# A change to a kernel

A Trainium2 kernel in raw Bass. Each change is traced through the code before it is run; then its result is given, and at the end why.

## The inputs

The reference program's inputs, by name, type and shape:

~~~text
r_dense_features: float32 [512, 128]
ids: int32 [512, 26]
tbl_0: float32 [12500, 128]
tbl_1: float32 [125000, 128]
tbl_2: float32 [12500, 128]
tbl_3: float32 [12500, 128]
tbl_4: float32 [12500, 128]
tbl_5: float32 [1250, 128]
tbl_6: float32 [1000, 128]
tbl_7: float32 [12500, 128]
tbl_8: float32 [1250, 128]
tbl_9: float32 [12500, 128]
tbl_10: float32 [1000, 128]
tbl_11: float32 [1000, 128]
tbl_12: float32 [1000, 128]
tbl_13: float32 [12500, 128]
tbl_14: float32 [1250, 128]
tbl_15: float32 [12500, 128]
tbl_16: float32 [1250, 128]
tbl_17: float32 [12500, 128]
tbl_18: float32 [1000, 128]
tbl_19: float32 [1000, 128]
tbl_20: float32 [1000, 128]
tbl_21: float32 [1000, 128]
tbl_22: float32 [1000, 128]
tbl_23: float32 [1000, 128]
tbl_24: float32 [1000, 128]
tbl_25: float32 [1000, 128]
W_top1: float32 [607, 512]
b_top1: float32 [512]
W_top2: float32 [512, 256]
b_top2: float32 [256]
W_top3: float32 [256, 1]
~~~

## The kernel

This version passes the check below.

~~~python
from contextlib import ExitStack
import concourse.bass as bass
from concourse import mybir
F32 = mybir.dt.float32
BF16 = mybir.dt.bfloat16
I32 = mybir.dt.int32
I16 = mybir.dt.int16
ALU = mybir.AluOpType
ACT = mybir.ActivationFunctionType
P = 128
BATCH = 512
EMB = 128
TABLES = 26
FEATS = TABLES + 1
SLOTS = 32
TILES = BATCH // P
QUADS = P // SLOTS
GROUPS = P // QUADS
PICKED = 8
GATHERED = TABLES - PICKED
PICK_ROWS = 1000
EMB_TILES = 3
COL_RING = 4
RING = 3
CHUNKS = 8
PR = PICK_ROWS // CHUNKS
PR16 = PR // 16 * 16
TURN = 4
TURNS = [(f, min(f + TURN, GATHERED + 1)) for f in range(0, GATHERED + 1, TURN)]
NT = len(TURNS)
RB = 3
BLOCKS = FEATS // RB
BLOCK_LEN = [FEATS - 1 - RB * k for k in range(BLOCKS)]
BLOCK_AT = [RB * sum(BLOCK_LEN[:k]) for k in range(BLOCKS)]
PAIRS = BLOCK_AT[-1] + RB * BLOCK_LEN[-1]
KC = -(-PAIRS // P)
H1 = 512
H2 = 256
N1 = H1 // P
N2 = H2 // P
GRAM_HALF = GROUPS // 2
PICK_TURNS = [0, 1, 2, 3, 4, 5, 7, 8]
TILE_TURNS = [
    {"gram0": 10, "gram1": 10, "rows": 11, "cols": 12, "layer1": 12, "layer2": 12},
    {"gram0": 12, "gram1": 13, "rows": 14, "cols": 15, "layer1": 15, "layer2": 15},
    {"gram0": 15, "gram1": 16, "rows": 17, "cols": 18, "layer1": 19, "layer2": 19},
    {"gram0": 20, "gram1": 20, "rows": 20, "cols": 20, "layer1": 20, "layer2": 20},
]
def dlrm_program(nc, dense, ids_rows, ids_cols, tables, w1, w2, small, out):
    with ExitStack() as ctx:
        def sb(name, shape, dt):
            return ctx.enter_context(nc.sbuf_tensor(name, shape, dt))
        def bank(name):
            return ctx.enter_context(nc.psum_tensor(name, [P, 512], F32))
        def sem(name):
            return ctx.enter_context(nc.semaphore(name))
        row_ids = sb("row_ids", [P, TILES, TABLES], I32)
        col_ids = sb("col_ids", [P, COL_RING, BATCH], I32)
        col_ids16 = sb("col_ids16", [P, COL_RING, BATCH], I16)
        chunk_row = sb("chunk_row", [P, CHUNKS], I32)
        chunk_rows = sb("chunk_rows", [P, CHUNKS, BATCH], I16)
        dense_sb = sb("dense_sb", [P, TILES, EMB], F32)
        emb = sb("emb", [P, EMB_TILES, GATHERED, EMB], F32)
        embT = sb("embT", [P, BATCH, SLOTS], F32)
        denseT = sb("denseT", [P, BATCH], F32)
        ident = sb("ident", [P, P], F32)
        ones = sb("ones", [P, P], F32)
        table = sb("table", [P, RING, CHUNKS, EMB], F32)
        rest = sb("rest", [P, 2, CHUNKS, EMB], F32)
        last_part = sb("last_part", [P, 2, CHUNKS, EMB], BF16)
        one_hot = sb("one_hot", [P, 2, CHUNKS, BATCH], BF16)
        dots = sb("dots", [P, 2, FEATS, GROUPS], F32)
        pairs = sb("pairs", [GROUPS, 2, QUADS, KC * P], F32)
        pairsT = sb("pairsT", [P, KC, P], F32)
        w1_sb = sb("w1_sb", [P, KC + 2, H1], F32)
        w1_dense = sb("w1_dense", [P, H1], F32)
        w2_sb = sb("w2_sb", [P, N1, H2], F32)
        small_sb = sb("small_sb", [P, N1 + N2 + N2], F32)
        h1 = sb("h1", [P, N1, P], F32)
        h2 = sb("h2", [P, N2, P], F32)
        y_sb = sb("y_sb", [1, BATCH], F32)
        b1 = small_sb[:, 0:N1]
        b2 = small_sb[:, N1:N1 + N2]
        w3 = small_sb[:, N1 + N2:N1 + 2 * N2]
        turn_ps = [bank("turn_ps0"), bank("turn_ps1")]
        pick_ps = [bank("pick_ps0"), bank("pick_ps1")]
        gram_ps = [bank("gram_ps0"), bank("gram_ps1")]
        row_ps = [bank("row_ps0"), bank("row_ps1")]
        layer1_ps = pick_ps
        y_ps = pick_ps[0]
        cols_ps = row_ps[0]
        layer2_ps = [row_ps[1], row_ps[0]]
        row_ids_in = sem("row_ids_in")
        col_ids_in = [sem(f"col_ids_in{j}") for j in range(PICKED)]
        dense_in = sem("dense_in")
        weights_in = sem("weights_in")
        table_in = [sem(f"table_in{j}") for j in range(PICKED)]
        rows_in = [[sem(f"rows_in{t}_{k}") for k in range(NT)] for t in range(TILES)]
        out_stored = sem("out_stored")
        ones_set = sem("ones_set")
        ident_set = sem("ident_set")
        chunk_row_set = sem("chunk_row_set")
        chunk_rows_set = sem("chunk_rows_set")
        ids16_set = sem("ids16_set")
        pads_set = sem("pads_set")
        w1_dense_set = sem("w1_dense_set")
        rest_set = sem("rest_set")
        parts_set = sem("parts_set")
        one_hot_set = sem("one_hot_set")
        picked = sem("picked")
        picked_out = sem("picked_out")
        turned = sem("turned")
        turned_out = sem("turned_out")
        gram_done = sem("gram_done")
        gram_out = sem("gram_out")
        rows_done = sem("rows_done")
        rows_out = [sem("rows_out_dve"), sem("rows_out_act")]
        cols_done = sem("cols_done")
        cols_out = sem("cols_out")
        layer1_done = sem("layer1_done")
        layer1_out = [sem("layer1_out_act"), sem("layer1_out_dve")]
        layer2_done = sem("layer2_done")
        layer2_out = [sem("layer2_out_act"), sem("layer2_out_dve")]
        y_done = sem("y_done")
        y_out = sem("y_out")
        even_blocks = (BLOCKS + 1) // 2
        odd_blocks = BLOCKS // 2
        def blocks_out(t, k):
            return t * (even_blocks if k % 2 == 0 else odd_blocks) + k // 2 + 1
        def row_block_views(t, k):
            n, at = BLOCK_LEN[k], BLOCK_AT[k]
            src = row_ps[k % 2][0:GROUPS, 0:RB * P].rearrange("p (r q f) -> p r q f", r=RB, q=QUADS)
            dst = pairs[:, t % 2, :, at:at + RB * n].rearrange("p q (r c) -> p r q c", r=RB)
            return dst, src[:, :, :, FEATS - n:FEATS]
        def upper_half(x):
            return x.bitcast(BF16).rearrange("p c (d e) -> p c d e", e=2)[:, :, :, 1]
        block = ctx.enter_context(nc.Block())
        @block.sync
        def _(sp):
            sp.dma_start(row_ids[:], ids_rows).then_inc(row_ids_in, 16)
            for j in range(PICKED):
                if j >= RING:
                    sp.wait_ge(picked, j - RING + 1)
                if j >= COL_RING:
                    sp.wait_ge(ids16_set, j - COL_RING + 1)
                sp.dma_start(col_ids[:, j % COL_RING], ids_cols[:, j]).then_inc(col_ids_in[j], 16)
                rows = tables[GATHERED + j].rearrange("(p c) d -> p c d", c=CHUNKS)
                sp.dma_start(table[0:PR16, j % RING], rows[0:PR16]).then_inc(table_in[j], 16)
                sp.dma_start(table[PR16:PR, j % RING], rows[PR16:PR]).then_inc(table_in[j], 16)
                if j == 0:
                    sp.dma_start(dense_sb[:], dense).then_inc(dense_in, 16)
                if j == RING - 1:
                    sp.dma_start(w1_sb[:], w1).then_inc(weights_in, 16)
                    sp.dma_start(w2_sb[:], w2).then_inc(weights_in, 16)
                    sp.dma_start(small_sb[:], small).then_inc(weights_in, 16)
            sp.wait_ge(y_out, TILES)
            sp.dma_start(out, y_sb[:]).then_inc(out_stored, 16)
            sp.wait_ge(out_stored, 16)
        @block.gpsimd
        def _(pool):
            nc.gpsimd.iota(chunk_row[:], [[1, CHUNKS]], base=0, channel_multiplier=CHUNKS).then_inc(chunk_row_set, 1)
            pool.wait_ge(ones_set, 1)
            nc.gpsimd.affine_select(out=ident[:], in_=ones[:], compare_op=ALU.is_equal, fill=0.0, base=0,
                                    pattern=[[-1, P]], channel_multiplier=1).then_inc(ident_set, 1)
            pool.wait_ge(row_ids_in, 16)
            for t in range(TILES):
                for k, (f0, f1) in enumerate(TURNS):
                    if t >= EMB_TILES:
                        pool.wait_ge(turned, (t - EMB_TILES) * NT + k + 1)
                    for f in range(max(f0, 1), f1):
                        pool.indirect_dma_start(
                            emb[:, t % EMB_TILES, f - 1], None, tables[f - 1],
                            bass.IndirectOffsetOnAxis(ap=row_ids[:, t, f - 1:f], axis=0)).then_inc(rows_in[t][k], 16)
        @block.tensor
        def _(pe):
            turns_made = 0
            def turn_until(n):
                nonlocal turns_made
                while turns_made < n:
                    x = turns_made
                    t, k = x // NT, x % NT
                    f0, f1 = TURNS[k]
                    if x == 0:
                        pe.wait_ge(ident_set, 1)
                        pe.wait_ge(dense_in, 16)
                    pe.wait_ge(rows_in[t][k], 16 * (f1 - max(f0, 1)))
                    if x >= 2:
                        pe.wait_ge(turned_out, x - 1)
                    for f in range(f0, f1):
                        rows = dense_sb[:, t] if f == 0 else emb[:, t % EMB_TILES, f - 1]
                        mm = pe.transpose(turn_ps[x % 2][:, (f - f0) * P:(f - f0 + 1) * P], rows, ident[:])
                    mm.then_inc(turned, 1)
                    turns_made += 1
            for j in range(PICKED):
                turn_until(PICK_TURNS[j])
                pe.wait_ge(table_in[j], 32)
                pe.wait_ge(one_hot_set, j + 1)
                if j >= 2:
                    pe.wait_ge(picked_out, j - 1)
                parts = [upper_half(table[0:PR, j % RING]), upper_half(rest[0:PR, j % 2]), last_part[0:PR, j % 2]]
                for n, part in enumerate(parts):
                    if n == 1:
                        pe.wait_ge(parts_set, j + 1)
                    for c in range(CHUNKS):
                        mm = pe.matmul(pick_ps[j % 2][:], part[:, c], one_hot[0:PR, j % 2, c],
                                       start=(n == 0 and c == 0), stop=(n == 2 and c == CHUNKS - 1))
                mm.then_inc(picked, 1)
            for t in range(TILES):
                due = TILE_TURNS[t]
                for half in range(2):
                    turn_until(due[f"gram{half}"])
                    if half == 0:
                        pe.wait_ge(turned_out, (t + 1) * NT)
                        if t == 0:
                            pe.wait_ge(picked_out, PICKED)
                            pe.wait_ge(pads_set, 2)
                    if t >= 1:
                        pe.wait_ge(gram_out, 2 * (t - 1) + half + 1)
                    for g in range(GRAM_HALF):
                        for q in range(QUADS):
                            b = t * P + q * GROUPS + half * GRAM_HALF + g
                            mm = pe.matmul(gram_ps[half][q * SLOTS:(q + 1) * SLOTS, g * FEATS:(g + 1) * FEATS],
                                           embT[:, b, :], embT[:, b, 0:FEATS], start=True, stop=True,
                                           tile_position=(0, q * SLOTS))
                    mm.then_inc(gram_done, 1)
                turn_until(due["rows"])
                pe.wait_ge(gram_out, 2 * (t + 1))
                if t >= 1:
                    pe.wait_ge(y_out, t)
                for k in range(BLOCKS):
                    if k >= 2:
                        pe.wait_ge(rows_out[k % 2], blocks_out(t, k - 2))
                    for r in range(RB):
                        mm = pe.transpose(row_ps[k % 2][0:GROUPS, r * P:(r + 1) * P],
                                          dots[:, t % 2, RB * k + r, :], ident[:])
                    mm.then_inc(rows_done, 1)
                turn_until(due["cols"])
                pe.wait_ge(rows_out[0], blocks_out(t, BLOCKS - 1))
                pe.wait_ge(rows_out[1], blocks_out(t, BLOCKS - 2))
                if t == 0:
                    pe.wait_ge(pads_set, 3)
                for c in range(KC):
                    for q in range(QUADS):
                        at = c * P + q * GROUPS
                        mm = pe.transpose(cols_ps[:, at:at + GROUPS], pairs[:, t % 2, q, c * P:(c + 1) * P],
                                          ident[0:GROUPS, 0:GROUPS])
                mm.then_inc(cols_done, 1)
                turn_until(due["layer1"])
                if t == 0:
                    pe.wait_ge(w1_dense_set, 1)
                if t >= 1:
                    pe.wait_ge(y_out, t)
                for n in range(N1):
                    dst = layer1_ps[n // 2][:, (n % 2) * P:(n % 2 + 1) * P]
                    pe.matmul(dst, w1_dense[:, n * P:(n + 1) * P], denseT[:, t * P:(t + 1) * P], start=True, stop=False)
                    if n == 0:
                        pe.wait_ge(cols_out, t + 1)
                    for c in range(KC):
                        mm = pe.matmul(dst, w1_sb[:, 2 + c, n * P:(n + 1) * P], pairsT[:, c],
                                       start=False, stop=(c == KC - 1))
                    if n % 2 == 1:
                        mm.then_inc(layer1_done, 1)
                turn_until(due["layer2"])
                for n in range(N2):
                    for c in range(N1):
                        if n == 0 and c % 2 == 0:
                            pe.wait_ge(layer1_out[c // 2], 2 * (t + 1))
                        mm = pe.matmul(layer2_ps[n][:, 0:P], w2_sb[:, c, n * P:(n + 1) * P], h1[:, c],
                                       start=(c == 0), stop=(c == N1 - 1))
                    mm.then_inc(layer2_done, 1)
                for c in range(N2):
                    pe.wait_ge(layer2_out[c], t + 1)
                    mm = pe.matmul(y_ps[0:1, 0:P], w3[:, c:c + 1], h2[:, c], start=(c == 0), stop=(c == N2 - 1))
                mm.then_inc(y_done, 1)
        @block.scalar
        def _(act):
            turns_out = 0
            def turn_until(n):
                nonlocal turns_out
                while turns_out < n:
                    x = turns_out
                    t, k = x // NT, x % NT
                    f0, f1 = TURNS[k]
                    src = turn_ps[x % 2][:, 0:(f1 - f0) * P].rearrange("p (f b) -> p f b", f=f1 - f0)
                    act.wait_ge(turned, x + 1)
                    if f0 == 0:
                        nc.scalar.copy(denseT[:, t * P:(t + 1) * P], src[:, 0])
                    nc.scalar.copy(embT[:, t * P:(t + 1) * P, f0:f1].rearrange("p b f -> p f b"),
                                   src).then_inc(turned_out, 1)
                    turns_out += 1
            act.wait_ge(chunk_row_set, 1)
            nc.scalar.copy(chunk_rows[:], chunk_row[:].rearrange("p (c o) -> p c o", o=1)
                           .to_broadcast([P, CHUNKS, BATCH])).then_inc(chunk_rows_set, 1)
            def narrow_ids(j):
                act.wait_ge(col_ids_in[j], 16)
                if j >= COL_RING:
                    act.wait_ge(one_hot_set, j - COL_RING + 1)
                nc.scalar.copy(col_ids16[:, j % COL_RING], col_ids[:, j % COL_RING]).then_inc(ids16_set, 1)
            for j in range(COL_RING):
                narrow_ids(j)
            for j in range(PICKED):
                turn_until(PICK_TURNS[j])
                act.wait_ge(picked, j + 1)
                nc.scalar.copy(embT[:, :, GATHERED + 1 + j], pick_ps[j % 2][:]).then_inc(picked_out, 1)
                if j + COL_RING < PICKED:
                    narrow_ids(j + COL_RING)
            for t in range(TILES):
                due = TILE_TURNS[t]
                turn_until(due["gram0"])
                turn_until(due["gram1"])
                turn_until(due["rows"])
                if t >= 2:
                    act.wait_ge(cols_done, t - 1)
                for k in range(1, BLOCKS, 2):
                    act.wait_ge(rows_done, t * BLOCKS + k + 1)
                    dst, src = row_block_views(t, k)
                    nc.scalar.copy(dst, src).then_inc(rows_out[1], 1)
                turn_until(due["cols"])
                turn_until(due["layer1"])
                if t == 0:
                    act.wait_ge(weights_in, 48)
                act.wait_ge(layer1_done, 2 * t + 1)
                if t >= 1:
                    act.wait_ge(layer2_done, 2 * t)
                for n in range(2):
                    nc.scalar.activation(h1[:, n], layer1_ps[0][:, n * P:(n + 1) * P], ACT.Relu,
                                         bias=b1[:, n:n + 1]).then_inc(layer1_out[0], 1)
                turn_until(due["layer2"])
                act.wait_ge(layer2_done, 2 * t + 1)
                if t >= 1:
                    act.wait_ge(y_done, t)
                nc.scalar.activation(h2[:, 0], layer2_ps[0][:, 0:P], ACT.Relu,
                                     bias=b2[:, 0:1]).then_inc(layer2_out[0], 1)
        @block.vector
        def _(dve):
            nc.vector.memset(ones[:], 1.0).then_inc(ones_set, 1)
            nc.vector.memset(embT[:, 0:BATCH // 2, FEATS:SLOTS], 0.0).then_inc(pads_set, 1)
            nc.vector.memset(embT[:, BATCH // 2:BATCH, FEATS:SLOTS], 0.0).then_inc(pads_set, 1)
            nc.vector.memset(pairs[:, :, :, PAIRS:KC * P], 0.0).then_inc(pads_set, 1)
            for j in range(PICKED):
                dve.wait_ge(table_in[j], 32)
                if j >= 2:
                    dve.wait_ge(picked, j - 1)
                whole = table[0:PR, j % RING]
                nc.vector.tensor_tensor(rest[0:PR, j % 2], whole, upper_half(whole), ALU.subtract).then_inc(rest_set, 1)
                if j == 0:
                    dve.wait_ge(chunk_rows_set, 1)
                dve.wait_ge(ids16_set, j + 1)
                nc.vector.tensor_tensor(one_hot[0:PR, j % 2], chunk_rows[0:PR],
                                        col_ids16[0:PR, j % COL_RING:j % COL_RING + 1].to_broadcast([PR, CHUNKS, BATCH]),
                                        ALU.is_equal).then_inc(one_hot_set, 1)
                dve.wait_ge(rest_set, j + 1)
                left = rest[0:PR, j % 2]
                nc.vector.tensor_tensor(last_part[0:PR, j % 2], left, upper_half(left), ALU.subtract).then_inc(parts_set, 1)
            dve.wait_ge(weights_in, 48)
            nc.vector.tensor_tensor(w1_dense[:], w1_sb[:, 0], w1_sb[:, 1], ALU.add).then_inc(w1_dense_set, 1)
            for t in range(TILES):
                for half in range(2):
                    dve.wait_ge(gram_done, 2 * t + half + 1)
                    if t >= 2:
                        dve.wait_ge(rows_done, (t - 1) * BLOCKS)
                    src = gram_ps[half][:, 0:GRAM_HALF * FEATS].rearrange("p (g f) -> p g f", f=FEATS)
                    dst = dots[:, t % 2, :, half * GRAM_HALF:(half + 1) * GRAM_HALF].rearrange("p f g -> p g f")
                    nc.vector.tensor_copy(dst, src).then_inc(gram_out, 1)
                if t >= 2:
                    dve.wait_ge(cols_done, t - 1)
                for k in range(0, BLOCKS, 2):
                    dve.wait_ge(rows_done, t * BLOCKS + k + 1)
                    dst, src = row_block_views(t, k)
                    nc.vector.tensor_copy(dst, src).then_inc(rows_out[0], 1)
                dve.wait_ge(cols_done, t + 1)
                if t >= 1:
                    dve.wait_ge(layer1_done, 2 * t)
                nc.vector.tensor_copy(pairsT[:].rearrange("p c b -> p (c b)"), cols_ps[:, 0:KC * P]).then_inc(cols_out, 1)
                dve.wait_ge(layer1_done, 2 * (t + 1))
                for n in range(2, N1):
                    nc.vector.tensor_scalar(h1[:, n], layer1_ps[1][:, (n - 2) * P:(n - 1) * P], b1[:, n:n + 1], 0.0,
                                            ALU.add, ALU.max).then_inc(layer1_out[1], 1)
                dve.wait_ge(layer2_done, 2 * (t + 1))
                nc.vector.tensor_scalar(h2[:, 1], layer2_ps[1][:, 0:P], b2[:, 1:2], 0.0,
                                        ALU.add, ALU.max).then_inc(layer2_out[1], 1)
                dve.wait_ge(y_done, t + 1)
                nc.vector.tensor_copy(y_sb[0:1, t * P:(t + 1) * P], y_ps[0:1, 0:P]).then_inc(y_out, 1)
def kernel(**inputs):
    import numpy as np
    import concourse.bacc as bacc
    from concourse.bass_utils import run_bass_kernel_spmd
    nc = bacc.Bacc("TRN2", target_bir_lowering=False, num_devices=1)
    arrays = {}
    def dram(name, array):
        array = np.ascontiguousarray(array)
        arrays[name] = array
        return nc.dram_tensor(name, array.shape, mybir.dt.from_np(array.dtype), kind="ExternalInput").ap()
    ids = np.asarray(inputs["ids"])
    ids_rows = dram("ids_rows", ids.reshape(TILES, P, TABLES).transpose(1, 0, 2))
    ids_cols = dram("ids_cols", ids[:, GATHERED:].T.reshape(1, PICKED, BATCH)).to_broadcast([P, PICKED, BATCH])
    dense = dram("dense", inputs["r_dense_features"]).rearrange("(t p) d -> p t d", p=P)
    tables = [dram(f"tbl_{i}", inputs[f"tbl_{i}"]) for i in range(TABLES)]
    w_in = np.asarray(inputs["W_top1"])
    w_rows = np.zeros(((KC + 2) * P, H1), w_in.dtype)
    n_pairs = FEATS * (FEATS - 1) // 2
    w_rows[0:P] = w_in[0:EMB]
    w_rows[P:2 * P] = w_in[EMB + n_pairs:]
    at = EMB
    for i in range(FEATS - 1):
        k, r = i // RB, i % RB
        to = 2 * P + BLOCK_AT[k] + r * BLOCK_LEN[k] + r
        n = FEATS - 1 - i
        w_rows[to:to + n] = w_in[at:at + n]
        at += n
    w1 = dram("w1", w_rows.reshape(KC + 2, P, H1).transpose(1, 0, 2))
    w2 = dram("w2", np.asarray(inputs["W_top2"]).reshape(N1, P, H2).transpose(1, 0, 2))
    small = dram("small", np.concatenate([
        np.asarray(inputs["b_top1"]).reshape(N1, P).T,
        np.asarray(inputs["b_top2"]).reshape(N2, P).T,
        np.asarray(inputs["W_top3"]).reshape(N2, P).T], axis=1))
    y = nc.dram_tensor("y", (1, BATCH), F32, kind="ExternalOutput").ap()
    dlrm_program(nc, dense, ids_rows, ids_cols, tables, w1, w2, small, y)
    result = run_bass_kernel_spmd(nc, [arrays], core_ids=[0])
    return result.results[0]["y"].reshape(BATCH, 1)
~~~

## The check

Each version is built for the chip and then run in the instruction-level simulator with its race detector on. The run must end, and the outputs must be finite and agree with the reference within bounds. A version can fail by a data race, a semaphore race, a deadlock, NaN or inf, wrong values, a read of memory that it has not written, or a refusal by the build. The simulator fills memory that was never written with NaN and refuses most reads of bytes that still belong to an earlier tile. The race detector takes semaphore waits and drains, with what follows from them, as order. Queue order serves between TensorE's matmuls and transposes, except in the row-tile case below; on another engine it does not order a compute instruction's write after an earlier compute instruction's read, whatever the distance. It also counts as data races, when nothing orders them, two engines on one PSUM bank and 32-partition quadrant, reads included; two matmuls from different row tiles of one tiling mode into one bank and quadrant; and two Pool instructions in which different Q7 cores both read or both write the same 16 partitions, the cores being counted from each operand's start partition. A wait on an engine's compute instruction covers its earlier compute instructions. Most reads of SBUF or PSUM bytes last written under another tensor's name are refused, padding included.

## Change 1, to the kernel above

~~~diff
--- before.py
+++ after.py
@@ -23,28 +23,30 @@
 COL_RING = 4
 RING = 3
 CHUNKS = 8
+HOT_CHUNKS = CHUNKS // 2
 PR = PICK_ROWS // CHUNKS
 PR16 = PR // 16 * 16
 TURN = 4
 TURNS = [(f, min(f + TURN, GATHERED + 1)) for f in range(0, GATHERED + 1, TURN)]
 NT = len(TURNS)
-RB = 3
-BLOCKS = FEATS // RB
-BLOCK_LEN = [FEATS - 1 - RB * k for k in range(BLOCKS)]
-BLOCK_AT = [RB * sum(BLOCK_LEN[:k]) for k in range(BLOCKS)]
-PAIRS = BLOCK_AT[-1] + RB * BLOCK_LEN[-1]
+PAIR_AT = [i * (FEATS - 1) - i * (i - 1) // 2 for i in range(FEATS)]
+PAIRS = FEATS * (FEATS - 1) // 2
 KC = -(-PAIRS // P)
+KLAST = PAIRS - (KC - 1) * P
+QROWS = P // GROUPS
+WEIGHT_LOADS = 6
 H1 = 512
 H2 = 256
 N1 = H1 // P
 N2 = H2 // P
 GRAM_HALF = GROUPS // 2
 PICK_TURNS = [0, 1, 2, 3, 4, 5, 7, 8]
+GRAM0_TURNS = 10
 TILE_TURNS = [
-    {"gram0": 10, "gram1": 10, "rows": 11, "cols": 12, "layer1": 12, "layer2": 12},
-    {"gram0": 12, "gram1": 13, "rows": 14, "cols": 15, "layer1": 15, "layer2": 15},
-    {"gram0": 15, "gram1": 16, "rows": 17, "cols": 18, "layer1": 19, "layer2": 19},
-    {"gram0": 20, "gram1": 20, "rows": 20, "cols": 20, "layer1": 20, "layer2": 20},
+    {"rows": 10, "cols": 10, "layer1": 11, "layer2": 12},
+    {"rows": 12, "cols": 13, "layer1": 14, "layer2": 15},
+    {"rows": 20, "cols": 20, "layer1": 20, "layer2": 20},
+    {"rows": 20, "cols": 20, "layer1": 20, "layer2": 20},
 ]
 def dlrm_program(nc, dense, ids_rows, ids_cols, tables, w1, w2, small, out):
     with ExitStack() as ctx:
@@ -70,7 +72,7 @@
         last_part = sb("last_part", [P, 2, CHUNKS, EMB], BF16)
         one_hot = sb("one_hot", [P, 2, CHUNKS, BATCH], BF16)
         dots = sb("dots", [P, 2, FEATS, GROUPS], F32)
-        pairs = sb("pairs", [GROUPS, 2, QUADS, KC * P], F32)
+        pairs = sb("pairs", [GROUPS, 2, QUADS, PAIRS], F32)
         pairsT = sb("pairsT", [P, KC, P], F32)
         w1_sb = sb("w1_sb", [P, KC + 2, H1], F32)
         w1_dense = sb("w1_dense", [P, H1], F32)
@@ -88,7 +90,6 @@
         row_ps = [bank("row_ps0"), bank("row_ps1")]
         layer1_ps = pick_ps
         y_ps = pick_ps[0]
-        cols_ps = row_ps[0]
         layer2_ps = [row_ps[1], row_ps[0]]
         row_ids_in = sem("row_ids_in")
         col_ids_in = [sem(f"col_ids_in{j}") for j in range(PICKED)]
@@ -100,9 +101,9 @@
         ones_set = sem("ones_set")
         ident_set = sem("ident_set")
         chunk_row_set = sem("chunk_row_set")
-        chunk_rows_set = sem("chunk_rows_set")
+        chunk_rows_set = [sem("chunk_rows_set_act"), sem("chunk_rows_set_dve")]
         ids16_set = sem("ids16_set")
-        pads_set = sem("pads_set")
+        pads_set = [sem("pads_set_dve"), sem("pads_set_pool")]
         w1_dense_set = sem("w1_dense_set")
         rest_set = sem("rest_set")
         parts_set = sem("parts_set")
@@ -116,22 +117,23 @@
         rows_done = sem("rows_done")
         rows_out = [sem("rows_out_dve"), sem("rows_out_act")]
         cols_done = sem("cols_done")
-        cols_out = sem("cols_out")
+        cols_out = [sem("cols_out_dve"), sem("cols_out_act")]
         layer1_done = sem("layer1_done")
         layer1_out = [sem("layer1_out_act"), sem("layer1_out_dve")]
         layer2_done = sem("layer2_done")
         layer2_out = [sem("layer2_out_act"), sem("layer2_out_dve")]
         y_done = sem("y_done")
         y_out = sem("y_out")
-        even_blocks = (BLOCKS + 1) // 2
-        odd_blocks = BLOCKS // 2
-        def blocks_out(t, k):
-            return t * (even_blocks if k % 2 == 0 else odd_blocks) + k // 2 + 1
-        def row_block_views(t, k):
-            n, at = BLOCK_LEN[k], BLOCK_AT[k]
-            src = row_ps[k % 2][0:GROUPS, 0:RB * P].rearrange("p (r q f) -> p r q f", r=RB, q=QUADS)
-            dst = pairs[:, t % 2, :, at:at + RB * n].rearrange("p q (r c) -> p r q c", r=RB)
-            return dst, src[:, :, :, FEATS - n:FEATS]
+        def row_views(t, i):
+            part, at = i % QROWS * GROUPS, i // QROWS % QUADS * P
+            src = row_ps[i // (QROWS * QUADS)][part:part + GROUPS, at:at + P].rearrange("p (q f) -> p q f", q=QUADS)
+            return pairs[:, t % 2, :, PAIR_AT[i]:PAIR_AT[i] + FEATS - 1 - i], src[:, :, i + 1:FEATS]
+        bank0_rows = QROWS * QUADS
+        def row_share(engine, b):
+            rows = range(bank0_rows) if b == 0 else range(bank0_rows, FEATS - 1)
+            return [i for i in rows if i % QROWS // 2 == engine]
+        def chunk_row_at(c):
+            return chunk_row[:, c:c + HOT_CHUNKS].rearrange("p (c o) -> p c o", o=1).to_broadcast([P, HOT_CHUNKS, BATCH])
         def upper_half(x):
             return x.bitcast(BF16).rearrange("p c (d e) -> p c d e", e=2)[:, :, :, 1]
         block = ctx.enter_context(nc.Block())
@@ -150,8 +152,12 @@
                 if j == 0:
                     sp.dma_start(dense_sb[:], dense).then_inc(dense_in, 16)
                 if j == RING - 1:
-                    sp.dma_start(w1_sb[:], w1).then_inc(weights_in, 16)
-                    sp.dma_start(w2_sb[:], w2).then_inc(weights_in, 16)
+                    sp.dma_start(w1_sb[:, 0], w1[0:EMB]).then_inc(weights_in, 16)
+                    sp.dma_start(w1_sb[:, 1], w1[EMB + PAIRS:]).then_inc(weights_in, 16)
+                    sp.dma_start(w1_sb[:, 2:KC + 1], w1[EMB:EMB + (KC - 1) * P].rearrange("(c p) n -> p c n", p=P))\
+                        .then_inc(weights_in, 16)
+                    sp.dma_start(w1_sb[0:KLAST, KC + 1], w1[EMB + (KC - 1) * P:EMB + PAIRS]).then_inc(weights_in, 16)
+                    sp.dma_start(w2_sb[:], w2.rearrange("(c p) n -> p c n", p=P)).then_inc(weights_in, 16)
                     sp.dma_start(small_sb[:], small).then_inc(weights_in, 16)
             sp.wait_ge(y_out, TILES)
             sp.dma_start(out, y_sb[:]).then_inc(out_stored, 16)
@@ -162,6 +168,7 @@
             pool.wait_ge(ones_set, 1)
             nc.gpsimd.affine_select(out=ident[:], in_=ones[:], compare_op=ALU.is_equal, fill=0.0, base=0,
                                     pattern=[[-1, P]], channel_multiplier=1).then_inc(ident_set, 1)
+            nc.gpsimd.memset(embT[:, BATCH // 2:BATCH, FEATS:SLOTS], 0.0).then_inc(pads_set[1], 1)
             pool.wait_ge(row_ids_in, 16)
             for t in range(TILES):
                 for k, (f0, f1) in enumerate(TURNS):
@@ -194,7 +201,6 @@
             for j in range(PICKED):
                 turn_until(PICK_TURNS[j])
                 pe.wait_ge(table_in[j], 32)
-                pe.wait_ge(one_hot_set, j + 1)
                 if j >= 2:
                     pe.wait_ge(picked_out, j - 1)
                 parts = [upper_half(table[0:PR, j % RING]), upper_half(rest[0:PR, j % 2]), last_part[0:PR, j % 2]]
@@ -202,49 +208,62 @@
                     if n == 1:
                         pe.wait_ge(parts_set, j + 1)
                     for c in range(CHUNKS):
+                        if n == 0 and c % HOT_CHUNKS == 0:
+                            pe.wait_ge(one_hot_set, CHUNKS // HOT_CHUNKS * j + c // HOT_CHUNKS + 1)
                         mm = pe.matmul(pick_ps[j % 2][:], part[:, c], one_hot[0:PR, j % 2, c],
                                        start=(n == 0 and c == 0), stop=(n == 2 and c == CHUNKS - 1))
                 mm.then_inc(picked, 1)
+            def gram(t, quarter):
+                if t >= TILES:
+                    return
+                half = quarter // 2
+                if quarter == 0:
+                    pe.wait_ge(turned_out, (t + 1) * NT)
+                    if t == 0:
+                        pe.wait_ge(picked_out, PICKED)
+                        pe.wait_ge(pads_set[0], 1)
+                        pe.wait_ge(pads_set[1], 1)
+                if t >= 1 and quarter % 2 == 0:
+                    pe.wait_ge(gram_out, 2 * (t - 1) + half + 1)
+                for g in range(quarter * GROUPS // 4, (quarter + 1) * GROUPS // 4):
+                    at = g % GRAM_HALF * FEATS
+                    for q in range(QUADS):
+                        b = t * P + q * GROUPS + g
+                        mm = pe.matmul(gram_ps[half][q * SLOTS:(q + 1) * SLOTS, at:at + FEATS],
+                                       embT[:, b, :], embT[:, b, 0:FEATS], start=True, stop=True,
+                                       tile_position=(0, q * SLOTS))
+                if quarter % 2 == 1:
+                    mm.then_inc(gram_done, 1)
+            turn_until(GRAM0_TURNS)
+            for quarter in range(4):
+                gram(0, quarter)
             for t in range(TILES):
                 due = TILE_TURNS[t]
-                for half in range(2):
-                    turn_until(due[f"gram{half}"])
-                    if half == 0:
-                        pe.wait_ge(turned_out, (t + 1) * NT)
-                        if t == 0:
-                            pe.wait_ge(picked_out, PICKED)
-                            pe.wait_ge(pads_set, 2)
-                    if t >= 1:
-                        pe.wait_ge(gram_out, 2 * (t - 1) + half + 1)
-                    for g in range(GRAM_HALF):
-                        for q in range(QUADS):
-                            b = t * P + q * GROUPS + half * GRAM_HALF + g
-                            mm = pe.matmul(gram_ps[half][q * SLOTS:(q + 1) * SLOTS, g * FEATS:(g + 1) * FEATS],
-                                           embT[:, b, :], embT[:, b, 0:FEATS], start=True, stop=True,
-                                           tile_position=(0, q * SLOTS))
-                    mm.then_inc(gram_done, 1)
                 turn_until(due["rows"])
                 pe.wait_ge(gram_out, 2 * (t + 1))
                 if t >= 1:
                     pe.wait_ge(y_out, t)
-                for k in range(BLOCKS):
-                    if k >= 2:
-                        pe.wait_ge(rows_out[k % 2], blocks_out(t, k - 2))
-                    for r in range(RB):
-                        mm = pe.transpose(row_ps[k % 2][0:GROUPS, r * P:(r + 1) * P],
-                                          dots[:, t % 2, RB * k + r, :], ident[:])
-                    mm.then_inc(rows_done, 1)
+                for i in range(0, FEATS, QROWS):
+                    rows = dots[:, t % 2, i:min(i + QROWS, FEATS)].rearrange("p r g -> p (r g)")
+                    at = i // QROWS % QUADS * P
+                    mm = pe.transpose(row_ps[i // bank0_rows][0:rows.shape[1], at:at + P], rows, ident[:])
+                    if i + QROWS == bank0_rows:
+                        mm.then_inc(rows_done, 1)
+                mm.then_inc(rows_done, 1)
+                gram(t + 1, 0)
                 turn_until(due["cols"])
-                pe.wait_ge(rows_out[0], blocks_out(t, BLOCKS - 1))
-                pe.wait_ge(rows_out[1], blocks_out(t, BLOCKS - 2))
-                if t == 0:
-                    pe.wait_ge(pads_set, 3)
+                pe.wait_ge(rows_out[0], t + 1)
+                pe.wait_ge(rows_out[1], t + 1)
                 for c in range(KC):
+                    n = P if c < KC - 1 else KLAST
                     for q in range(QUADS):
-                        at = c * P + q * GROUPS
-                        mm = pe.transpose(cols_ps[:, at:at + GROUPS], pairs[:, t % 2, q, c * P:(c + 1) * P],
-                                          ident[0:GROUPS, 0:GROUPS])
+                        at = c % 2 * P + q * GROUPS
+                        mm = pe.transpose(row_ps[c // 2][0:n, at:at + GROUPS],
+                                          pairs[:, t % 2, q, c * P:c * P + n], ident[0:GROUPS, 0:GROUPS])
+                    if c == 1:
+                        mm.then_inc(cols_done, 1)
                 mm.then_inc(cols_done, 1)
+                gram(t + 1, 1)
                 turn_until(due["layer1"])
                 if t == 0:
                     pe.wait_ge(w1_dense_set, 1)
@@ -254,12 +273,15 @@
                     dst = layer1_ps[n // 2][:, (n % 2) * P:(n % 2 + 1) * P]
                     pe.matmul(dst, w1_dense[:, n * P:(n + 1) * P], denseT[:, t * P:(t + 1) * P], start=True, stop=False)
                     if n == 0:
-                        pe.wait_ge(cols_out, t + 1)
+                        pe.wait_ge(cols_out[0], t + 1)
+                        pe.wait_ge(cols_out[1], t + 1)
                     for c in range(KC):
-                        mm = pe.matmul(dst, w1_sb[:, 2 + c, n * P:(n + 1) * P], pairsT[:, c],
+                        k = P if c < KC - 1 else KLAST
+                        mm = pe.matmul(dst, w1_sb[0:k, 2 + c, n * P:(n + 1) * P], pairsT[0:k, c],
                                        start=False, stop=(c == KC - 1))
                     if n % 2 == 1:
                         mm.then_inc(layer1_done, 1)
+                gram(t + 1, 2)
                 turn_until(due["layer2"])
                 for n in range(N2):
                     for c in range(N1):
@@ -268,6 +290,7 @@
                         mm = pe.matmul(layer2_ps[n][:, 0:P], w2_sb[:, c, n * P:(n + 1) * P], h1[:, c],
                                        start=(c == 0), stop=(c == N1 - 1))
                     mm.then_inc(layer2_done, 1)
+                gram(t + 1, 3)
                 for c in range(N2):
                     pe.wait_ge(layer2_out[c], t + 1)
                     mm = pe.matmul(y_ps[0:1, 0:P], w3[:, c:c + 1], h2[:, c], start=(c == 0), stop=(c == N2 - 1))
@@ -289,12 +312,11 @@
                                    src).then_inc(turned_out, 1)
                     turns_out += 1
             act.wait_ge(chunk_row_set, 1)
-            nc.scalar.copy(chunk_rows[:], chunk_row[:].rearrange("p (c o) -> p c o", o=1)
-                           .to_broadcast([P, CHUNKS, BATCH])).then_inc(chunk_rows_set, 1)
+            nc.scalar.copy(chunk_rows[:, 0:HOT_CHUNKS], chunk_row_at(0)).then_inc(chunk_rows_set[0], 1)
             def narrow_ids(j):
                 act.wait_ge(col_ids_in[j], 16)
                 if j >= COL_RING:
-                    act.wait_ge(one_hot_set, j - COL_RING + 1)
+                    act.wait_ge(one_hot_set, CHUNKS // HOT_CHUNKS * (j - COL_RING + 1))
                 nc.scalar.copy(col_ids16[:, j % COL_RING], col_ids[:, j % COL_RING]).then_inc(ids16_set, 1)
             for j in range(COL_RING):
                 narrow_ids(j)
@@ -304,21 +326,26 @@
                 nc.scalar.copy(embT[:, :, GATHERED + 1 + j], pick_ps[j % 2][:]).then_inc(picked_out, 1)
                 if j + COL_RING < PICKED:
                     narrow_ids(j + COL_RING)
+            turn_until(GRAM0_TURNS)
             for t in range(TILES):
                 due = TILE_TURNS[t]
-                turn_until(due["gram0"])
-                turn_until(due["gram1"])
                 turn_until(due["rows"])
                 if t >= 2:
-                    act.wait_ge(cols_done, t - 1)
-                for k in range(1, BLOCKS, 2):
-                    act.wait_ge(rows_done, t * BLOCKS + k + 1)
-                    dst, src = row_block_views(t, k)
-                    nc.scalar.copy(dst, src).then_inc(rows_out[1], 1)
+                    act.wait_ge(cols_done, 2 * (t - 1))
+                for b in range(2):
+                    act.wait_ge(rows_done, 2 * t + b + 1)
+                    for i in row_share(1, b):
+                        dst, src = row_views(t, i)
+                        last = nc.scalar.copy(dst, src)
+                last.then_inc(rows_out[1], 1)
                 turn_until(due["cols"])
+                act.wait_ge(cols_done, 2 * (t + 1))
+                if t >= 1:
+                    act.wait_ge(layer1_done, 2 * t)
+                nc.scalar.copy(pairsT[0:KLAST, KC - 1], row_ps[1][0:KLAST, 0:P]).then_inc(cols_out[1], 1)
                 turn_until(due["layer1"])
                 if t == 0:
-                    act.wait_ge(weights_in, 48)
+                    act.wait_ge(weights_in, 16 * WEIGHT_LOADS)
                 act.wait_ge(layer1_done, 2 * t + 1)
                 if t >= 1:
                     act.wait_ge(layer2_done, 2 * t)
@@ -334,51 +361,67 @@
         @block.vector
         def _(dve):
             nc.vector.memset(ones[:], 1.0).then_inc(ones_set, 1)
-            nc.vector.memset(embT[:, 0:BATCH // 2, FEATS:SLOTS], 0.0).then_inc(pads_set, 1)
-            nc.vector.memset(embT[:, BATCH // 2:BATCH, FEATS:SLOTS], 0.0).then_inc(pads_set, 1)
-            nc.vector.memset(pairs[:, :, :, PAIRS:KC * P], 0.0).then_inc(pads_set, 1)
+            nc.vector.memset(embT[:, 0:BATCH // 2, FEATS:SLOTS], 0.0).then_inc(pads_set[0], 1)
+            dve.wait_ge(chunk_row_set, 1)
+            nc.vector.tensor_copy(chunk_rows[:, HOT_CHUNKS:CHUNKS], chunk_row_at(HOT_CHUNKS)).then_inc(chunk_rows_set[1], 1)
             for j in range(PICKED):
-                dve.wait_ge(table_in[j], 32)
                 if j >= 2:
                     dve.wait_ge(picked, j - 1)
+                if j == 0:
+                    dve.wait_ge(chunk_rows_set[0], 1)
+                    dve.wait_ge(chunk_rows_set[1], 1)
+                dve.wait_ge(ids16_set, j + 1)
+                for c in range(0, CHUNKS, HOT_CHUNKS):
+                    nc.vector.tensor_tensor(one_hot[0:PR, j % 2, c:c + HOT_CHUNKS], chunk_rows[0:PR, c:c + HOT_CHUNKS],
+                                            col_ids16[0:PR, j % COL_RING:j % COL_RING + 1]
+                                            .to_broadcast([PR, HOT_CHUNKS, BATCH]),
+                                            ALU.is_equal).then_inc(one_hot_set, 1)
+                dve.wait_ge(table_in[j], 32)
                 whole = table[0:PR, j % RING]
                 nc.vector.tensor_tensor(rest[0:PR, j % 2], whole, upper_half(whole), ALU.subtract).then_inc(rest_set, 1)
-                if j == 0:
-                    dve.wait_ge(chunk_rows_set, 1)
-                dve.wait_ge(ids16_set, j + 1)
-                nc.vector.tensor_tensor(one_hot[0:PR, j % 2], chunk_rows[0:PR],
-                                        col_ids16[0:PR, j % COL_RING:j % COL_RING + 1].to_broadcast([PR, CHUNKS, BATCH]),
-                                        ALU.is_equal).then_inc(one_hot_set, 1)
                 dve.wait_ge(rest_set, j + 1)
                 left = rest[0:PR, j % 2]
                 nc.vector.tensor_tensor(last_part[0:PR, j % 2], left, upper_half(left), ALU.subtract).then_inc(parts_set, 1)
-            dve.wait_ge(weights_in, 48)
+            dve.wait_ge(weights_in, 16 * WEIGHT_LOADS)
             nc.vector.tensor_tensor(w1_dense[:], w1_sb[:, 0], w1_sb[:, 1], ALU.add).then_inc(w1_dense_set, 1)
+            def gram_half_out(t, half):
+                if t >= TILES:
+                    return
+                dve.wait_ge(gram_done, 2 * t + half + 1)
+                if t >= 2:
+                    dve.wait_ge(rows_done, 2 * (t - 1))
+                src = gram_ps[half][:, 0:GRAM_HALF * FEATS].rearrange("p (g f) -> p g f", f=FEATS)
+                dst = dots[:, t % 2, :, half * GRAM_HALF:(half + 1) * GRAM_HALF].rearrange("p f g -> p g f")
+                nc.vector.tensor_copy(dst, src).then_inc(gram_out, 1)
+            gram_half_out(0, 0)
+            gram_half_out(0, 1)
             for t in range(TILES):
-                for half in range(2):
-                    dve.wait_ge(gram_done, 2 * t + half + 1)
-                    if t >= 2:
-                        dve.wait_ge(rows_done, (t - 1) * BLOCKS)
-                    src = gram_ps[half][:, 0:GRAM_HALF * FEATS].rearrange("p (g f) -> p g f", f=FEATS)
-                    dst = dots[:, t % 2, :, half * GRAM_HALF:(half + 1) * GRAM_HALF].rearrange("p f g -> p g f")
-                    nc.vector.tensor_copy(dst, src).then_inc(gram_out, 1)
                 if t >= 2:
-                    dve.wait_ge(cols_done, t - 1)
-                for k in range(0, BLOCKS, 2):
-                    dve.wait_ge(rows_done, t * BLOCKS + k + 1)
-                    dst, src = row_block_views(t, k)
-                    nc.vector.tensor_copy(dst, src).then_inc(rows_out[0], 1)
-                dve.wait_ge(cols_done, t + 1)
+                    dve.wait_ge(cols_done, 2 * (t - 1))
+                for b in range(2):
+                    dve.wait_ge(rows_done, 2 * t + b + 1)
+                    for i in row_share(0, b):
+                        dst, src = row_views(t, i)
+                        last = nc.vector.tensor_copy(dst, src)
+                last.then_inc(rows_out[0], 1)
+                dve.wait_ge(cols_done, 2 * t + 1)
                 if t >= 1:
                     dve.wait_ge(layer1_done, 2 * t)
-                nc.vector.tensor_copy(pairsT[:].rearrange("p c b -> p (c b)"), cols_ps[:, 0:KC * P]).then_inc(cols_out, 1)
+                nc.vector.tensor_copy(pairsT[:, 0:2].rearrange("p c b -> p (c b)"),
+                                      row_ps[0][:, 0:2 * P]).then_inc(cols_out[0], 1)
+                gram_half_out(t + 1, 0)
                 dve.wait_ge(layer1_done, 2 * (t + 1))
+                if t >= 1:
+                    dve.wait_ge(layer2_done, 2 * t)
                 for n in range(2, N1):
                     nc.vector.tensor_scalar(h1[:, n], layer1_ps[1][:, (n - 2) * P:(n - 1) * P], b1[:, n:n + 1], 0.0,
                                             ALU.add, ALU.max).then_inc(layer1_out[1], 1)
                 dve.wait_ge(layer2_done, 2 * (t + 1))
+                if t >= 1:
+                    dve.wait_ge(y_done, t)
                 nc.vector.tensor_scalar(h2[:, 1], layer2_ps[1][:, 0:P], b2[:, 1:2], 0.0,
                                         ALU.add, ALU.max).then_inc(layer2_out[1], 1)
+                gram_half_out(t + 1, 1)
                 dve.wait_ge(y_done, t + 1)
                 nc.vector.tensor_copy(y_sb[0:1, t * P:(t + 1) * P], y_ps[0:1, 0:P]).then_inc(y_out, 1)
 def kernel(**inputs):
@@ -396,20 +439,8 @@
     ids_cols = dram("ids_cols", ids[:, GATHERED:].T.reshape(1, PICKED, BATCH)).to_broadcast([P, PICKED, BATCH])
     dense = dram("dense", inputs["r_dense_features"]).rearrange("(t p) d -> p t d", p=P)
     tables = [dram(f"tbl_{i}", inputs[f"tbl_{i}"]) for i in range(TABLES)]
-    w_in = np.asarray(inputs["W_top1"])
-    w_rows = np.zeros(((KC + 2) * P, H1), w_in.dtype)
-    n_pairs = FEATS * (FEATS - 1) // 2
-    w_rows[0:P] = w_in[0:EMB]
-    w_rows[P:2 * P] = w_in[EMB + n_pairs:]
-    at = EMB
-    for i in range(FEATS - 1):
-        k, r = i // RB, i % RB
-        to = 2 * P + BLOCK_AT[k] + r * BLOCK_LEN[k] + r
-        n = FEATS - 1 - i
-        w_rows[to:to + n] = w_in[at:at + n]
-        at += n
-    w1 = dram("w1", w_rows.reshape(KC + 2, P, H1).transpose(1, 0, 2))
-    w2 = dram("w2", np.asarray(inputs["W_top2"]).reshape(N1, P, H2).transpose(1, 0, 2))
+    w1 = dram("w1", inputs["W_top1"])
+    w2 = dram("w2", inputs["W_top2"])
     small = dram("small", np.concatenate([
         np.asarray(inputs["b_top1"]).reshape(N1, P).T,
         np.asarray(inputs["b_top2"]).reshape(N2, P).T,
~~~

### Trace

1. The diff, in order.
 - Constants: HOT_CHUNKS = 4. Pairs are packed densely (PAIR_AT, PAIRS = 351, KC = 3, KLAST = 95), QROWS = 4, WEIGHT_LOADS = 6, GRAM0_TURNS = 10. TILE_TURNS loses its gram keys.
 - `pairs` shrinks to 351 columns and `cols_ps` goes.
 - `chunk_rows_set`, `pads_set` and `cols_out` become pairs of semaphores.
 - New helpers: `row_views`, `row_share`, `chunk_row_at`.
 - SP: four loads of w1, with w2 and small still one each.
 - Pool: a memset of the second half of the embT pads.
 - PE: one-hot waits per half of the chunks, gram in quarters pulled one tile ahead, rows transposed four at a time, cols over two banks, layer 1 with K = 95 in the last chunk.
 - ACT: half of chunk_rows, a share of the rows, the last chunk of pairsT.
 - DVE: the one-hot in two halves before `rest`, gram evacuation one tile ahead, a share of the rows.
 - Host: W_top1 and W_top2 are passed raw.

2. Pair layout. PAIR_AT is 0, 26, 51, ..., and for i = 25 it is 650 - 300 = 350, length 1, ending at 351. It matches raw order w_in[128:479]. Loads: w1[0:128], w1[479:] (128 rows, as the old host code put them in w_rows[P:2P]), w1[128:384] into slots 2 and 3, w1[384:479] into partitions 0..94 of slot 4. With w2 and small that is six increments of 16, equal to the awaited 96. Layer 1 reads only 0:95 of slot 4 and of pairsT chunk 2, so the unwritten partitions 95..127 are not read. Closed.

3. Picks. `one_hot_set` rises twice per table. PE waits for 2j+1 at c = 0 and 2j+2 at c = 4: for j = 0, 1 and 2; for j = 7, 15 and 16. Does `narrow_ids(4)` overwrite col_ids16 slot 0 too early? It waits for `one_hot_set` 2, both halves of j = 0. For j = 7 it waits for 8, both halves of j = 3. `rest` and `one_hot` slot j%2 are rewritten after `picked` j-1, and that pick itself waited for parts_set, so the DVE reads are covered. Table slot reuse on SP rests on `picked` j-2 in the same way. Closed.

4. chunk_rows. ACT writes chunks 0..3 and DVE chunks 4..7, each after chunk_row_set. At j = 0 DVE waits for both semaphores before its first read. Closed.

5. Pads. DVE writes samples 0..255, Pool 256..511, slots 27..31. PE waits for both semaphores before the first gram. The Pool memset and affine_select both start at partition 0, so each Q7 core keeps its own 16 partitions. Closed.

6. Row transposes at t = 0. i = 0, 4, 8, 12 go to row_ps0 at columns 0, 128, 256, 384; `rows_done` rises at i = 12. i = 16, 20, 24 go to row_ps1, the last with three rows and 96 partitions; `rows_done` becomes 2. `row_views` for i = 25 takes partitions 32..63, columns 256..383 of row_ps1: written. Do DVE and ACT collide in one bank? `i % QROWS // 2 == engine` gives DVE partitions 0..63 and ACT 64..127, and the Trainium skill's PSUM page says different quadrants of a bank may be accessed together. PE is then in the other bank. Each copy has one input, with 32 partitions starting at a multiple of 32. Closed.

7. Cols at t = 0. PE waits for both `rows_out` before overwriting either bank. Chunks 0 and 1 go to row_ps0, then `cols_done` 1; chunk 2 goes to row_ps1 partitions 0..94, then 2. DVE reads bank 0 after 1, ACT reads bank 1 after 2. PE waits for both cols_out in layer 1, ahead of layer 2's reuse of the banks. Closed.

8. Gram at t = 0. PE has made 10 turns before gram(0, 0), which needs turned_out 5. After rows, `gram(t + 1, 0)` is gram(1, 0), waiting on turned_out (1+1)*5 = 10. PE made 10 and ACT's `turn_until(GRAM0_TURNS)` evacuates 10. It passes. Quarter 0 waits for gram_out 1 and quarter 2 for gram_out 2, both already met. DVE's gram_half_out(1, 0) needs gram_done 3, from quarter 1 before layer 1; gram_half_out(1, 1) needs 4, from quarter 3 before the y matmul. No cycle in tile 0.

9. Are the turns for tile 2 made before its first gram? The PE count goes to 8 in the picks, 10 before the loop, then in tile 0 rows 10, cols 10, layer1 11, layer2 12. In tile 1, `turn_until(due["rows"])` asks for 12, already made. Then come the row transposes and `gram(t + 1, 0)` with t = 1, so gram(2, 0). Its first line is `pe.wait_ge(turned_out, (t + 1) * NT)` with inner t = 2 and NT = 5 (turns start at 0, 4, 8, 12, 16), so it waits for 15.

10. Who can raise turned_out to 15? Only ACT, one increment per turn, each behind `act.wait_ge(turned, x + 1)`. `turned` comes only from PE's turn_until, and PE has issued x = 0..11. Hence turned stops at 12 and turned_out cannot exceed 12. PE's next turns are in `turn_until(due["cols"])` (13), `due["layer1"]` (14) and `due["layer2"]` (15), all behind the wait in PE program order.

11. Does another engine have a way around? ACT in tile 1 finishes its rows share, then `turn_until(due["cols"])` waits for turned 13, which PE never gives. DVE waits for cols_done 3, which the cols transposes behind PE's wait would give. SP waits for y_out 4. Pool, at tile 3, turn 2, needs turned 13. All five stop. The old code called gram for tile 2 in iteration 2, where its "gram0" was 15; the new table gives 12 for tile 1's "rows" although the need moved there.

12. Tile 2 would be sound: "rows" is 20, and gram(3, 0) needs 20. gram(4, ...) returns at once. Only tile 1's row of the table falls short.

13. Does anything fail sooner? At tile 1's rows, PE reuses row_ps only after y_out 1, which follows the layer 2 evacuations. Pick banks reused by layer 1 are covered by picked_out 8. dots[1] is first written after tile 0's rows have read dots[0]. Turns 10 and 11 write embT samples of tile 2 while gram reads tile 1, which are disjoint. `pairs` shrank, so space is no issue. No race or refusal appears.

14. Ranking: the wait for turned_out 15 with only 12 turns issued holds on every schedule, since it depends on PE program order alone. The forecast is a hang in tile 1 at gram(2, 0), with no earlier fault found.

Verdict before the run: it deadlocks (chance of passing: 2 in 100).

### Result

The version deadlocked.

~~~text
DeadlockException: Deadlock detected!
simulate(): machine quiescent with 6 timeline(s) still parked — deadlock:
  Core 0: PE waits for ACT, ACT waits for PE.
  Core 0: PE is stuck at I-954 (EventSemaphore, just before kernel.py:232): turned_out (Sem155) is 12 and must be >= 15. ACT I-1524 (TensorCopy, kernel.py:311) would add 1, but ACT is stuck at it; 7 more instructions would add to it.
  Core 0: ACT is stuck at I-1524 (TensorCopy, kernel.py:311): turned (Sem154) is 12 and must be >= 13. PE I-992 (Matmult, kernel.py:198) would add 1, but comes 37 instructions after I-954, where PE is stuck; 7 more instructions would add to it.
  Core 0: SP is stuck at I-94 (DMACopy, kernel.py:163): y_out (Sem171) is 1 and must be >= 4. DVE I-1738 (TensorCopy, kernel.py:426) would add 1, but comes 11 instructions after I-1722, where DVE is stuck; 2 more instructions would add to it.
  Core 0: DVE is stuck at I-1722 (EventSemaphore, just before kernel.py:410): cols_done (Sem161) is 2 and must be >= 3. PE I-1002 (Matmult, kernel.py:261) would add 1, but comes 46 instructions after I-954, where PE is stuck; 5 more instructions would add to it.
  Core 0: PL is stuck at I-1817 (EventSemaphore, just after kernel.py:178): barrier_Pool_Activation_PE_DVE_SP_gather (Sem96) is 0 and must be >= 4. ACT I-1808 (Drain, just after kernel.py:359) would add 1, but comes 57 instructions after I-1524, where ACT is stuck; 3 more instructions would add to it.
~~~

## Trying a fix

Steps 9 to 11 already found this fault: PE I-954 is the `turned_out` wait of gram(2, 0), at 12 and needing 15, while ACT I-1524 needs `turned` 13 from I-992, 37 instructions behind PE's wait. Tile 1's `"rows"` entry must supply all 15 turns on both engines.

~~~diff
--- before.py
+++ after.py
@@ -45,5 +45,5 @@
 TILE_TURNS = [
     {"rows": 10, "cols": 10, "layer1": 11, "layer2": 12},
-    {"rows": 12, "cols": 13, "layer1": 14, "layer2": 15},
+    {"rows": 15, "cols": 15, "layer1": 15, "layer2": 15},
     {"rows": 20, "cols": 20, "layer1": 20, "layer2": 20},
     {"rows": 20, "cols": 20, "layer1": 20, "layer2": 20},
~~~

PE and ACT both read the table, so both reach 15 turns before tile 1's rows, and gram(2, 0) can pass. Turns 12 to 14 need only tile 2's gathers, which wait for no turn. They write samples of tile 2, which no gram reads yet. Tile 2 asks for 20, as gram(3, 0) needs. The remaining risk is a fault in the later tiles that the hang hid; the counts for `dots`, `pairs`, `h1`, `h2` and the shared banks hold there. Chance of passing: 92 in 100.

The patched version passed the check.

The run confirms the cause and shows no fault behind it in the simulator; the patched version was not run on a chip. The patch cures the fault. It gives up the spread of tile 2's last three turns over `"cols"`, `"layer1"` and `"layer2"`.

The cause's "must supply" is false: `"layer2": 15` in tile 0 also puts them ahead. So is "need only tile 2's gathers": turns 12 to 14 also wait for `turned_out` 11 to 13.

## Why change 1 failed

The deciding rule comes from the code: a wait can never be met when the increments that it still lacks depend on instructions behind it in its own queue. ACT would give the missing `turned_out` increments, but they depend on PE turns that stand behind PE's wait. The Trainium skill's page on debugging hangs names an unsatisfiable set of semaphore waits as a cause, so a chip would hang too (not run). Before the change, tile 2's gram stood in iteration 2, behind its own `"gram0": 15`.

The trace in hindsight. The forecast before the first run was right. Steps 9 and 10 decided it.

Step 11 is false in "Pool, at tile 3, turn 2, needs turned 13". The wait is `(t - EMB_TILES) * NT + k + 1`, which gives 3 there and at most 5, all met by the turns made. Its "All five stop" is therefore wrong as meant: Pool finished its gathers and is parked only at the closing barrier, as I-1817 shows.

The result bears out that nothing stops the run before tile 1. The patched version keeps the rest of the change, so no other part of it fails the simulator's check.

To carry over. When work for tile t + 1 is pulled into iteration t, recount each producer quota issued earlier in the same queue, here the `turn_until` counts, against the waits of the moved block for every tile, not just the first.
